# A change to a kernel

A Trainium2 kernel in raw Bass. Each change is traced through the code before it is run; then its result is given, and at the end why.

## The inputs

The reference program's inputs, by name, type and shape:

~~~text
x: float32 [1250, 768]
src: int32 [40000]
dst: int32 [40000]
edge_type_3: int32 [40000]
node_type_3: int32 [1250]
L0_gnn_node_emb: float32 [3, 128]
L0_gnn_w_rel1: float32 [3, 896, 896]
L0_gnn_w_root1: float32 [896, 896]
L0_gnn_b1: float32 [896]
L0_gnn_w_rel2: float32 [3, 896, 768]
L0_gnn_w_root2: float32 [896, 768]
L0_gnn_b2: float32 [768]
L0_gnn_w_rel3: float32 [3, 768, 768]
L0_gnn_w_root3: float32 [768, 768]
L0_gnn_b3: float32 [768]
L0_ffn_router_w: float32 [768, 8]
L0_ffn_wi: float32 [8, 768, 384]
L0_ffn_wo: float32 [8, 384, 768]
L1_gnn_W: float32 [768, 768]
L1_gnn_b: float32 [768]
L1_ffn_norm1_w: float32 [768]
L1_ffn_norm1_b: float32 [768]
L1_ffn_qkv_w: float32 [2304, 768]
L1_ffn_qkv_b: float32 [2304]
L1_ffn_proj_w: float32 [768, 768]
L1_ffn_proj_b: float32 [768]
L1_ffn_norm2_w: float32 [768]
L1_ffn_norm2_b: float32 [768]
L1_ffn_w_gate: float32 [768, 8]
L1_ffn_W1: float32 [8, 768, 384]
L1_ffn_b1: float32 [8, 384]
L1_ffn_W2: float32 [8, 384, 768]
L1_ffn_b2: float32 [8, 768]
~~~

## The kernel

This version passes the check below. Parts that the changes do not touch are left out, as marked.

~~~python
from contextlib import ExitStack
import concourse.bass as bass
from concourse import mybir
F32, F16 = mybir.dt.float32, mybir.dt.float16
I32, U32, U16 = mybir.dt.int32, mybir.dt.uint32, mybir.dt.uint16
ALU = mybir.AluOpType
ACT = mybir.ActivationFunctionType
AX_X = mybir.AxisListType.X
N = 1250
TP = 125
NT = N // TP
D = 768
KD = D // 128
NREL = 3
EP = 125
NBUCKET = NREL * NT
# ... lines 17 to 25 left out
BANKS3 = ((0, 512), (512, 512), (1024, 226))
PICKS = {"m0": 1, "m1": 2}
SLOT_TILES = {tag: (n * N + 127 * EXPERTS) // 128 for tag, n in PICKS.items()}
TABLE_COLS = {tag: n + 1 for tag, n in SLOT_TILES.items()}
# ... lines 30 to 46 stand in the diff
        sems = {}
        def sem(name):
            if name not in sems:
                sems[name] = ctx.enter_context(nc.semaphore(name))
            return sems[name]
        def sb(name, shape, dt=F32, scope=ctx):
            return scope.enter_context(nc.sbuf_tensor(name, shape, dt))
# ... lines 54 to 65 left out
        before = sb("before", [128, 128], F16)
        ones_col = sb("ones_col", [128, 2], F16)
        eye8 = sb("eye8", [128, EXPERTS])
        node_type = sb("node_type", [128, NT], I32)
# ... lines 70 to 75 left out
        soft = sb("soft", [128, NT, EXPERTS])
        share = sb("share", [128, 4, NT])
        recip = sb("recip", [128, 2])
        router32 = sb("router32", [128, KD, EXPERTS])
# ... lines 80 to 86 stand in the diff
        qk_bias = sb("qk_bias", [128, 12])
        b1_cols = sb("b1_cols", [128, EXPERTS * KH])
        mt = ExitStack()
        rows_ring = sb("rows_ring", [128, 3, 2 * D], F16, mt)
# ... lines 91 to 101 left out
        token_slot_i = sb("token_slot_i", [128, 3, 2, NT], I32, mt)
# ... lines 103 to 106 left out
        expert_tiles_i = sb("expert_tiles_i", [128, EXPERTS], I32, mt)
        expert_start = sb("expert_start", [128, EXPERTS + 1], F32, mt)
        expert_start_i = sb("expert_start_i", [128, EXPERTS + 1], I32, mt)
# ... lines 110 to 118 left out
        hT_hi = sb("hT_hi", [128, 7, N], F16)
        hT_lo = sb("hT_lo", [128, 7, N], F16)
        hT_hi_flat, hT_lo_flat = (t[:, :, :].rearrange("p k n -> p (k n)") for t in (hT_hi, hT_lo))
        acc = sb("acc", [128, NT, 896])
# ... lines 123 to 129 stand in the diff
        y = ExitStack()
        y_hi = sb("y_hi", [128, NT, 448], F16, y)
        y_lo = sb("y_lo", [128, NT, 448], F16, y)
        edge = ExitStack()
        pad_records = [sb(f"pad_records{i}", [128, cols, 4], F32, edge) for i, cols in enumerate(TABLE_COLS.values())]
        lane_f = sb("lane_f", [128, EJ], F32, edge)
        tile_f = sb("tile_f", [128, EJ], F32, edge)
        dst1 = sb("dst1", [128, EJ], F32, edge)
        src1 = sb("src1", [128, EJ], F32, edge)
        perm_tile = sb("perm_tile", [128, PERM_RING, ETILES + 1], F16, edge)
        perm_dst = sb("perm_dst", [128, PERM_RING, 128], F16, edge)
        perm_src = sb("perm_src", [128, PERM_RING, 128], F16, edge)
        early = ExitStack()
        early_rows = [[sb(f"early_{q}{r}", [128, NT, 448], F16, early) for q in ("hi", "lo")] for r in range(NREL)]
        early_hi, early_lo = ([e[q] for e in early_rows] for q in range(2))
        early.close()
        e_src = sb("e_src", [128, EJ], I32, edge)
        e_dst = sb("e_dst", [128, EJ], I32, edge)
# ... lines 148 to 157 stand in the diff
        cum = sb("cum", [128, EJ + 1], F32, edge)
        col_i = sb("col_i", [128, EJ], I32, edge)
        col16 = sb("col16", [128, EJ], F16, edge)
        tiles_i = sb("tiles_i", [128, 2], I32, edge)
        tiles_f = sb("tiles_f", [128, 1], F32, edge)
        tiles16 = sb("tiles16", [128, 2], F16, edge)
        first_slot = sb("first_slot", [128, 1], F32, edge)
        slot = sb("slot", [128, 2, EJ], F32, edge)
        slot_i = sb("slot_i", [128, EJ], I32, edge)
        lane_i = sb("lane_i", [128, EJ], I32, edge)
        tile_i = sb("tile_i", [128, EJ], I32, edge)
        edge.close()
        adj_all = sb("adj", [128, NBUCKET * N + 4], F16, y)
        adj = adj_all[:, 0:NBUCKET * N].rearrange("p (b n) -> p b n", n=N)
# ... lines 172 to 182 left out
        gate_t = sb("gate_t", [EXPERTS, N], F32, e1)
# ... lines 184 to 192 left out
        q_a = sb("q_a", [128, 2, N], F16, at)
        k_a = sb("k_a", [128, 2, N], F16, at)
        q_b = sb("q_b", [128, 2, N], F16, at)
        k_b = sb("k_b", [128, 2, N], F16, at)
# ... lines 197 to 200 left out
        ot_hi = sb("ot_hi", [128, N], F16, at)
        ot_lo = sb("ot_lo", [128, N], F16, at)
        at.close()
        ps = ctx.enter_context(nc.psum_tensor("ps", [128, 8, 512], F32))
        x3_dram = nc.dram_tensor("x3_dram", [N, D], F32, kind="Internal").ap()
        early_dram = nc.dram_tensor("early_products", [2 * NREL, 2, TP, NT * 448], F16, kind="Internal").ap()
        rows_dram = nc.dram_tensor("token_rows", [N, 2 * D], F16, kind="Internal").ap()
        table_dram, moe_dram = {}, {}
        for tag, cols_ in TABLE_COLS.items():
            table_dram[tag] = nc.dram_tensor(f"table_{tag}", [128 * cols_, 4], F32, kind="Internal").ap()
            moe_dram[tag] = nc.dram_tensor(f"moe_{tag}", [N + 128 * cols_, D], F32, kind="Internal").ap()
# ... lines 212 to 216 left out
        for L, (K, O, nm) in enumerate(LAYERS):
# ... lines 218 to 221 left out
            for n, (c, r) in enumerate(order):
# ... lines 223 to 240 left out
        def row(reg3, i, lo, hi, parts=TP):
            return reg3[:parts, bass.ds(i, 1), lo:hi].rearrange("p o n -> p (o n)")
        def cols(t2, start, n, parts=128):
            return t2[:parts, bass.ds(start, n)]
# ... lines 245 to 247 left out
        def all_rows(v, c0=0, c1=None):
            v = v.rearrange("(o d) -> o d", o=1)
            return lambda lo, hi: v[:, c0:c1].broadcast_to([hi - lo, v[:, c0:c1].shape[1]])
# ... lines 251 to 257 left out
        def parts_of(L, when):
            for n, (_, c, r, g) in enumerate(s for s in steps if s[0] == L):
# ... lines 260 to 264 left out
        def early_columns(n, m):
            if n < 7:
                return range(PERM * (NT * (n - 1) + m), PERM * (NT * (n - 1) + m + 1))
            first = 6 * NT * PERM
            return range(first + (EJ - first) * m // NT, first + (EJ - first) * (m + 1) // NT)
# ... lines 270 to 284 left out
        def _(sp):
            for t, n in ((e_src, "src"), (e_dst, "dst"), (e_typ, "typ")):
# ... lines 287 to 331 left out
        def _(pool):
# ... lines 333 to 376 left out
            for s in range(NT):
                t = adj[:TP, 2 * NT + s, :]
                pool.wait_ge(sem("adj_first"), s + 1)
                pool.tensor_tensor(t, t, adj[:TP, NT + s, :], ALU.add).then_inc(sem("adj_second"), 1)
            for s in range(NT):
                dg = adj[:TP, 2 * NT + s, s * TP:(s + 1) * TP]
# ... lines 383 to 385 left out
            def move_rows(tag):
                pool.wait_ge(sem("padded"), 32)
                pool.wait_ge(sem("records"), nth(tag))
                for c in range(PICKS[tag]):
                    for m in range(NT):
                        pool.indirect_dma_start(table_dram[tag][:, :],
                                                bass.IndirectOffsetOnAxis(ap=token_addr[:TP, c, m:m + 1], axis=0),
                                                records[:TP, c, m, :], None).then_inc(sem(f"{tag}_records_out"), 16)
                pool.wait_ge(sem(f"{tag}_table"), 1)
                for i, n in enumerate((4, 3, 3)):
                    pool.wait_ge(sem(f"{tag}_rows_out{i}"), PARTS * n)
                pool.nop().then_inc(sem(f"{tag}_out_free"), 2)
                def gather(t):
# ... lines 399 to 402 left out
                    pool.indirect_dma_start(rows_ring[:, t % 3, :], None, rows_dram[:, :],
                                            bass.IndirectOffsetOnAxis(ap=gather_row[:, t:t + 1], axis=0)
# ... lines 405 to 407 left out
                for t in range(SLOT_TILES[tag]):
                    if t + 2 < TABLE_COLS[tag]:
                        gather(t + 2)
                    if t:
                        pool.wait_ge(sem(f"{tag}_scattered"), 16 * t)
                        pool.nop().then_inc(sem(f"{tag}_out_free"), 1)
                    pool.wait_ge(sem(f"{tag}_o_left"), t + 2)
                    pool.wait_ge(sem(f"{tag}_o_right"), t + 2)
                    rows_of_tile = bass.IndirectOffsetOnAxis(ap=scatter_row[:, t:t + 1], axis=0)
# ... lines 417 to 437 left out
        def _(act):
# ... lines 439 to 464 left out
            def load_back(z):
                for q, t in enumerate(early_back_rows(z)):
                    spread(act, lambda lo, hi: t[lo:hi, :, :].rearrange("p m n -> p (m n)"),
                           lambda lo, hi: early_dram[z, q, lo:hi, :], f"early_back{z % 2}")
            def relational(L, when="late"):
                K, O, nm = LAYERS[L]
                Oc = O // 2
                for n, c, r, g, product, aggregation, stored in parts_of(L, when):
# ... lines 473 to 489 left out
                    if product:
                        with act.Fori(0, NT // 2) as i:
                            for u in range(2):
                                act.wait_ge(sem("y_full"), NT * (8 * L + n) + 2 * i + u + 1)
                                act.activation(row(dst, 2 * i + u, 0, Oc), ps[:TP, u, 0:Oc], ACT.Copy
                                               ).then_inc(sem("y_high"), 1)
                        if stored:
                            act.wait_ge(sem("y_free"), 2 + NT * (8 * L + n + 1))
                            for q, t in enumerate((early_hi[r], early_lo[r])):
# ... lines 499 to 502 left out
            act.wait_ge(sem("h0_ready"), 1)
            spread(act, lambda lo, hi: bias_b[lo:hi, 0:896], all_rows(a["b1"]), "bias_in")
            transposed("t0", 7, ACT.Copy)
# ... lines 506 to 520 stand in the diff
            adjacency(9, NBUCKET // 2)
            relational(0)
            for L in (1, 2):
                act.wait_ge(sem("z_free"), 2 + 6 * NT * L)
# ... lines 525 to 545 left out
            def experts(tag):
# ... lines 547 to 551 left out
                def tile(x, t, nxt=lambda *parts: None):
# ... lines 553 to 567 left out
                    act.activation(row(out_ring, t % 2, 0, 384, 128), ps[:, 4, 0:384], ACT.Copy,
                                   scale=slot_gate[:, bass.ds(t, 1)]).then_inc(sem(f"{tag}_o_left"), 1)
                    nxt(3, 4, 5)
                for x in range(EXPERTS):
                    lo = act.value_load(expert_start_i[0:1, x:x + 1], min_val=0, max_val=SLOT_TILES[tag])
                    hi = act.value_load(expert_start_i[0:1, x + 1:x + 2], min_val=1, max_val=SLOT_TILES[tag])
                    with act.Fori(lo, lo + 1) as t:
# ... lines 575 to 578 left out
                    with act.If(lo + 1 < hi):
                        with act.Fori(lo + 1, hi) as t:
                            tile(x, t)
                act.wait_ge(sem(f"{tag}_o_left"), hi + 1)
                act.nop().then_inc(sem(f"{tag}_o_left"), SLOT_TILES[tag])
# ... lines 584 to 598 left out
            for c in range(2):
                if c:
                    act.wait_ge(sem("gz_full"), NT)
                with act.Fori(0, NT // 2) as i:
                    for u in range(2):
                        m = 2 * i + u
                        act.wait_ge(sem("gy_full"), NT * c + m + 1)
                        act.activation(row(y_hi, m, 0, 384), ps[:TP, u, 0:384], ACT.Copy,
                                       scale=dinv[:TP, bass.ds(m, 1)]).then_inc(sem("gy_high"), 1)
# ... lines 608 to 613 left out
            for c in range(2):
                with act.Fori(0, NT // 2) as i:
                    for u in range(2):
                        m = 2 * i + u
                        act.wait_ge(sem("v_biased"), NT * c + m + 1)
                        act.activation(v_parts[:TP, bass.ds(m, 1), 6 * c:6 * c + 6, 0:HD].rearrange("p o h d -> p (o h) d"),
# ... lines 620 to 623 left out
            act.nop().then_inc(sem("exp_done"), 5)
            def queries_keys(j):
                job = 6 * j
                for which in range(2):
                    for c0, w in NODE_COLS:
# ... lines 629 to 632 left out
                        for hh in range(2):
                            P0 = slice(64 * hh, 64 * hh + 64)
                            p, b = ps[P0, (job - 1) % 2, 0:w], qk_bias[P0, 6 * which + j:6 * which + j + 1]
                            act.activation((q_a, k_a)[which][0:64, hh, c0:c0 + w], p, ACT.Identity, bias=b)
                            act.activation(qk32[0:64, hh, 0:w], p, ACT.Identity, bias=b).then_inc(sem("qk_moved"), 1)
            queries_keys(0)
            for j in range(HEADS // 2):
                for h2 in range(2):
# ... lines 641 to 643 left out
                    act.activation(q_b[64:65, h2, 1000:N], ps[64:65, 3 * h2 + 2, 0:250], ACT.Copy,
                                   scale=-1.0).then_inc(sem("max_set"), 1)
                with act.Fori(0, NT // 2) as qc:
# ... lines 647 to 659 left out
                for t, (c0, w) in enumerate(((0, 500), (500, 500), (1000, 250))):
# ... lines 661 to 663 left out
                    act.activation(ot_hi[:, c0:c0 + w], ps[:, 5 + t, 0:w], ACT.Copy).then_inc(sem("ot_high"), 1)
# ... lines 665 to 679 left out
            act.dma_start(whole(out), whole(moe_dram["m1"][0:N, :])).then_inc(sem("stored"), 16)
            act.wait_ge(sem("stored"), 16)
        @block.vector
        def _(dve):
            count = [0]
            def then(ins):
                count[0] += 1
                ins.then_inc(sem("dve_step"), 1)
                dve.wait_ge(sem("dve_step"), count[0])
# ... lines 689 to 691 left out
            def bcast(col, n):
                return col.to_broadcast([TP, NT, n])
            dve.memset(zeros[:, :], 0.0)
            dve.memset(slot[:EP, :, :], 0.0)
            dve.memset(cum[:, 0:1], 0.0)
            dve.wait_ge(sem("iota_ready"), 4)
            then(dve.tensor_scalar(ident[:, :], iota_n[:, :128], pidx[:, 0:1], None, ALU.is_equal))
            dve.memset(one_of[:, :], 1.0)
            dve.tensor_scalar(ident16[:, :], iota_n[:, :128], pidx[:, 0:1], None, ALU.is_equal)
            dve.tensor_scalar(pick_col[:, :], iota_n[:, :184], 60.0, None, ALU.is_equal)
            then(dve.tensor_scalar(before[:, :], iota_n[:, :128], pidx[:, 0:1], None, ALU.is_gt))
            dve.scalar_tensor_tensor(pick_col[:, :], iota_n[:, :184], 124.0, pick_col[:, :], ALU.is_equal, ALU.add)
            dve.scalar_tensor_tensor(pick_row[:, :], ident16[:, 0:64], 128.0, ident16[:, 64:128], ALU.mult, ALU.add)
# ... lines 705 to 716 stand in the diff
            dve.tensor_scalar(src1[:EP, :], src_loc[:EP, :], 1.0, None, ALU.add)
            dve.wait_ge(sem("col_counts"), 1)
            then(dve.tensor_tensor_scan(cum[:124, 1:EJ + 1], ps[:124, 2, 0:EJ], zeros[:124, 0:EJ], 0.0, ALU.add, ALU.add))
            then(dve.tensor_scalar(tiles_i[:124, 0:1], cum[:124, EJ:EJ + 1], 127.0, None, ALU.add))
            then(dve.tensor_scalar(tiles_i[:124, 1:2], tiles_i[:124, 0:1], 7, None, ALU.arith_shift_right))
            then(dve.tensor_scalar(tiles_f[:124, :], tiles_i[:124, 1:2], float(UNIT - 1), 683.0, ALU.add, ALU.mult))
            then(dve.tensor_copy(tiles_i[:124, 0:1], tiles_f[:124, :]))
            then(dve.tensor_scalar(tiles_i[:124, 1:2], tiles_i[:124, 0:1], 11, None, ALU.arith_shift_right))
# ... lines 725 to 731 stand in the diff
            dve.tensor_copy(col16[:124, :], col_i[:124, :]).then_inc(sem("columns_ready"), 1)
            def select(b):
                dve.wait_ge(sem("ranks"), b + 1)
                if b >= 2:
                    dve.wait_ge(sem("rank_used"), b - 1)
# ... lines 737 to 743 stand in the diff
                dve.tensor_copy(tile_f[:EP, :], tile_i[:EP, :])
                then(dve.tensor_copy(lane_f[:EP, :], lane_i[:EP, :]))
                dve.nop().then_inc(sem("slots_ready"), 1)
            def permute(j, k):
                dve.wait_ge(sem("perm_free"), j + 1)
                lane = cols(lane_f, j, 1, EP)
                dve.tensor_scalar(perm_tile[:EP, k, 0:ETILES], iota_n[:EP, :ETILES], cols(tile_f, j, 1, EP), None, ALU.is_equal)
                dve.tensor_scalar(perm_dst[:EP, k, :], iota_n[:EP, :128], lane, cols(dst1, j, 1, EP), ALU.is_equal, ALU.mult)
                dve.tensor_scalar(perm_src[:EP, k, :], iota_n[:EP, :128], lane, cols(src1, j, 1, EP), ALU.is_equal, ALU.mult
# ... lines 753 to 765 left out
            def normalized(dst, m):
                return dve.tensor_scalar(dst, acc[:TP, m, 0:D], meanvar[:TP, m, 0:1], rstd[:TP, m:m + 1],
                                         ALU.subtract, ALU.mult)
            def low_parts(tag, m, K, relu):
                for q, (k0, k1) in enumerate(((0, 4), (4, K))):
# ... lines 771 to 780 left out
            def normalized_transposed(tag, affine=False, pack=None):
# ... lines 782 to 784 left out
                for m in range(NT + 1):
                    if m < NT:
# ... lines 787 to 792 left out
                        if affine:
                            then(ins)
                            then(dve.tensor_tensor(s, s, ln_w[:TP, :], ALU.mult))
# ... lines 796 to 807 left out
            for t in range(3):
                ins = dve.tensor_scalar(share[:TP, t, :], type_f[:TP, :], float(t), None, ALU.is_equal)
# ... lines 810 to 812 left out
            def embed():
                for t in range(3):
                    for m in range(NT):
                        e, row_, one = acc[:TP, m, D:896], bias_b[:TP, 128 * t:128 * (t + 1)], share[:TP, t, m:m + 1]
                        if t == 0:
                            ins = dve.tensor_scalar(e, row_, one, None, ALU.mult)
                        else:
                            ins = dve.scalar_tensor_tensor(e, row_, one, e, ALU.mult, ALU.add)
# ... lines 821 to 827 left out
            def relational(L, when="late"):
# ... lines 829 to 831 left out
                for n, c, r, g, product, aggregation, stored in parts_of(L, when):
                    c0, c1 = c * Oc, (c + 1) * Oc
                    y_hi_, y_lo_ = (early_hi[r], early_lo[r]) if stored else (y_hi, y_lo)
                    def left(m):
                        if r is None:
                            dve.wait_ge(sem("y_full"), NT * (8 * L + n) + m + 1)
                            dve.tensor_tensor(row(acc, m, c0, c1), ps[:TP, m % 2, 0:Oc], bias_b[:TP, c0:c1], ALU.add
                                              ).then_inc(sem("y_free"), 1)
                        else:
                            dve.wait_ge(sem("y_high"), NT * (6 * L + 3 * c + r) + m + 1)
                            dve.tensor_tensor(row(y_lo_, m, 0, Oc), ps[:TP, m % 2, 0:Oc], row(y_hi_, m, 0, Oc), ALU.subtract
                                              ).then_inc(sem("y_free"), 1)
                    if when == "early":
                        for m in range(NT):
                            if n:
                                for j in early_columns(n, m):
# ... lines 848 to 854 stand in the diff
                    elif product:
                        with dve.Fori(0, NT // 2) as i:
                            for u in range(2):
                                m = 2 * i + u
                                if r is None:
                                    dve.wait_ge(sem("y_full"), NT * (8 * L + n) + m + 1)
                                    dve.tensor_tensor(row(acc, m, c0, c1), ps[:TP, u, 0:Oc], bias_b[:TP, c0:c1], ALU.add
                                                      ).then_inc(sem("y_free"), 1)
                                else:
                                    dve.wait_ge(sem("y_high"), NT * (6 * L + 3 * c + r) + m + 1)
                                    dve.tensor_tensor(row(y_lo_, m, 0, Oc), ps[:TP, u, 0:Oc], row(y_hi_, m, 0, Oc), ALU.subtract
                                                      ).then_inc(sem("y_free"), 1)
                    if aggregation:
# ... lines 868 to 870 left out
                        with dve.Fori(0, NT // 2) as i:
                            for u in range(2):
                                m = 2 * i + u
                                dve.wait_ge(sem("z_full"), NT * (6 * L + z) + m + 1)
                                dve.scalar_tensor_tensor(row(acc, m, c0, c1), ps[:TP, 2 + u, 0:Oc],
                                                         row(inv_cnt, m, r, r + 1), row(acc, m, c0, c1),
                                                         ALU.mult, ALU.add).then_inc(sem("z_free"), 1)
                if when == "late":
                    dve.wait_ge(sem("z_free"), 2 + 6 * NT * (L + 1))
            dve.nop().then_inc(sem("y_free"), 2)
            dve.nop().then_inc(sem("z_free"), 2)
            relational(0, "early")
            dve.wait_ge(sem("perm_free"), PERM_RING + EJ)
# ... lines 884 to 904 stand in the diff
            dve.wait_ge(sem("counts"), 1)
            cnt = ps[:TP, 7, 0:NBUCKET].rearrange("p (m r) -> p m r", r=NREL)
            then(dve.tensor_scalar(inv_cnt[:TP, :, :], cnt, 1.0, None, ALU.max))
            then(dve.reciprocal(inv_cnt[:TP, :, :], inv_cnt[:TP, :, :]))
            then(dve.scalar_tensor_tensor(inv_cnt[:TP, :, :], cnt, 1.0, inv_cnt[:TP, :, :], ALU.min, ALU.mult))
# ... lines 910 to 936 left out
            def slots(tag):
# ... lines 938 to 958 left out
                then(dve.tensor_scalar(expert_slot0[:, :], expert_start[:, 0:EXPERTS], 128.0, None, ALU.mult))
# ... lines 960 to 963 left out
                for c in range(picks):
                    then(dve.tensor_tensor(picked_slot[:TP, :, :], chosen[:TP, c, :, :], expert_slot[:TP, :, :], ALU.mult))
# ... lines 966 to 971 left out
                    then(dve.scalar_tensor_tensor(token_addr_f[:TP, c, :], token_addr_f[:TP, c, :], float(TABLE_COLS[tag]),
                                                  tile, ALU.mult, ALU.add))
# ... lines 974 to 980 left out
                dve.nop().then_inc(sem("records"), 1)
# ... lines 982 to 994 left out
            def experts(tag):
# ... lines 996 to 1000 left out
                dve.nop().then_inc(sem(f"{tag}_table"), 1)
                dve.nop().then_inc(sem(f"{tag}_o_left"), 1)
                dve.nop().then_inc(sem(f"{tag}_o_right"), 1)
                tokens_low(tag, 0)
                def tile(t, nxt=lambda *parts: None):
# ... lines 1006 to 1020 left out
                    dve.tensor_scalar(row(out_ring, t % 2, 384, D, 128), ps[:, 5, 0:384], slot_gate[:, bass.ds(t, 1)],
                                      None, ALU.mult).then_inc(sem(f"{tag}_o_right"), 1)
                    nxt(3, 4, 5)
                for x in range(EXPERTS):
                    lo = dve.value_load(expert_start_i[0:1, x:x + 1], min_val=0, max_val=SLOT_TILES[tag])
                    hi = dve.value_load(expert_start_i[0:1, x + 1:x + 2], min_val=1, max_val=SLOT_TILES[tag])
                    with dve.Fori(lo, lo + 1) as t:
# ... lines 1028 to 1035 left out
                dve.nop().then_inc(sem(f"{tag}_o_right"), SLOT_TILES[tag])
# ... lines 1037 to 1057 left out
            dve.nop().then_inc(sem("gy_free"), 2)
            dve.nop().then_inc(sem("gz_free"), 2)
            for c in range(2):
                c0, c1 = 384 * c, 384 * (c + 1)
                with dve.Fori(0, NT // 2) as i:
                    for u in range(2):
                        m = 2 * i + u
                        dve.wait_ge(sem("gy_high"), NT * c + m + 1)
                        dve.scalar_tensor_tensor(row(y_lo, m, 0, 384), ps[:TP, u, 0:384], dinv[:TP, bass.ds(m, 1)],
                                                 row(y_hi, m, 0, 384), ALU.mult, ALU.subtract).then_inc(sem("gy_free"), 1)
                with dve.Fori(0, NT // 2) as i:
                    for u in range(2):
                        m = 2 * i + u
                        dve.wait_ge(sem("gz_full"), NT * c + m + 1)
                        dve.scalar_tensor_tensor(row(acc, m, c0, c1), ps[:TP, 2 + u, 0:384], dinv[:TP, bass.ds(m, 1)],
                                                 row(acc, m, c0, c1), ALU.mult, ALU.add).then_inc(sem("gz_free"), 1)
# ... lines 1074 to 1088 left out
            dve.nop().then_inc(sem("v_low"), 2)
            dve.nop().then_inc(sem("p_low"), 2)
            dve.nop().then_inc(sem("o_free"), 2)
            dve.nop().then_inc(sem("pr_free"), 4)
            dve.nop().then_inc(sem("max_free"), 2)
            for c in range(2):
                with dve.Fori(0, NT // 2) as i:
                    for u in range(2):
# ... lines 1097 to 1103 left out
                        vp = lambda lo, hi: v_parts[:TP, bass.ds(m, 1), 6 * c:6 * c + 6, lo:hi].rearrange("p o h d -> p (o h) d")
                        dve.tensor_tensor(vp(HD + 1, 129), v32.rearrange("p (h d) -> p h d", d=HD), vp(0, HD), ALU.subtract
                                          ).then_inc(sem("v_low"), 1)
            def queries_keys(j):
                job = 6 * j
                for which in range(2):
                    for c0, w in NODE_COLS:
# ... lines 1111 to 1113 left out
                        lo = q_b[0:64, :, c0:c0 + w] if which == 0 else k_a[64:128, :, c0:c0 + w]
                        dup = q_a[64:128, :, c0:c0 + w] if which == 0 else k_b[0:64, :, c0:c0 + w]
                        dve.tensor_copy(dup, hi[0:64, :, c0:c0 + w])
                        dve.tensor_tensor(lo, qk32[0:64, :, 0:w], hi[0:64, :, c0:c0 + w], ALU.subtract
# ... lines 1118 to 1123 left out
            for j in range(HEADS // 2):
                for h2 in range(2):
                    with dve.Fori(0, NT // 2) as i:
                        for u in range(2):
                            t = 2 * i + u
                            dve.wait_ge(sem("max_full"), (2 * j + h2) * NT + t + 1)
                            dve.reduce_max(row_max[:TP, h2, bass.ds(t, 1)],
                                           ps[:TP, 3 * u:3 * u + 3, :].rearrange("p a b -> p (a b)")[:, :N], AX_X
# ... lines 1132 to 1140 left out
                def o_out(qc, h2):
                    n = 10 * j + 2 * qc + h2
                    for u in range(2):
# ... lines 1144 to 1146 left out
                        dve.tensor_scalar(row(o_pair, 2 * qc + u, 64 * h2, 64 * h2 + 64), ps[:TP, 5 + u, 0:HD],
                                          recip[:TP, u:u + 1], None, ALU.mult).then_inc(sem("o_free"), 1)
                p_low_parts(0, 0)
                with dve.Fori(0, NT // 2 - 1) as qc:
# ... lines 1151 to 1159 left out
                for t, (c0, w) in enumerate(((0, 500), (500, 500), (1000, 250))):
                    dve.wait_ge(sem("ot_high"), 3 * j + t + 1)
                    dve.tensor_tensor(ot_lo[:, c0:c0 + w], ps[:, 5 + t, 0:w], ot_hi[:, c0:c0 + w], ALU.subtract
# ... lines 1163 to 1165 left out
                with dve.Fori(0, NT // 2) as i:
                    for u in range(2):
                        m = 2 * i + u
                        for c in range(2):
                            q = 2 * NT * j + 2 * m + c
                            dve.wait_ge(sem("pr_full"), q + 1)
                            av = row(acc, m, 384 * c, 384 * (c + 1))
# ... lines 1173 to 1182 left out
            then(dve.tensor_tensor(share[:TP, 3, :], share[:TP, 1, :], share[:TP, 2, :], ALU.mult))
            for m in range(NT):
                dve.tensor_scalar(gates[:TP, m, :], eye8[:TP, :], top_idx_f[:TP, m, 0:1], share[:TP, 2, m:m + 1],
                                  ALU.is_equal, ALU.mult)
                ins = dve.tensor_scalar(soft[:TP, m, :], eye8[:TP, :], top_idx_f[:TP, m, 1:2], share[:TP, 3, m:m + 1],
                                        ALU.is_equal, ALU.mult)
# ... lines 1189 to 1198 left out
                for c in range(2):
                    dve.wait_ge(sem("gb_full"), 2 * m + c + 1)
                    av = acc[:TP, m, 384 * c:384 * (c + 1)]
                    dve.tensor_tensor(av, ps[:TP, c + 4 * (m % 2), 0:384], av, ALU.add).then_inc(sem("gb_free"), 1)
# ... lines 1203 to 1217 stand in the diff
                if b >= 6:
                    pe.wait_ge(sem("rank_used"), b - 5)
                pe.matmul(p, before[:EP, :EP], mask[:EP, b, :], start=True, stop=False)
                pe.matmul(p, pick_row[:124, b:b + 1].to_broadcast([124, EP]), col16[:124, :],
                          start=False, stop=True).then_inc(sem("ranks"), 1)
            def permute(j, k):
                pe.wait_ge(sem("perm_ready"), j + 1)
                for q, t in enumerate((perm_dst, perm_src)):
                    ins = pe.matmul(ps[:, 2 + q, 0:ETILES], t[:EP, k, :], perm_tile[:EP, k, 0:ETILES],
                                    start=(j == 0), stop=(j == EJ - 1), skip_group_check=True)
                ins.then_inc(sem("perm_free"), 1)
# ... lines 1229 to 1231 left out
            def three(p, xs, ws, first=True, last=True):
                (xh, xl), (wh, wl) = xs, ws
                pe.matmul(p, xh, wh, start=first, stop=False)
                pe.matmul(p, xh, wl, start=False, stop=False)
                return pe.matmul(p, xl, wh, start=False, stop=last)
# ... lines 1237 to 1259 left out
            def node_rows(K, m, w, p, c0=0, c1=None):
# ... lines 1261 to 1265 left out
            def relational(L, when="late"):
                K, O, nm = LAYERS[L]
                Oc = O // 2
                for n, c, r, g, product, aggregation, stored in parts_of(L, when):
                    if product:
                        w = weights(g)
                    if when == "early":
                        for m in range(NT):
# ... lines 1274 to 1280 stand in the diff
                                    permute(j, j % PERM_RING)
                        continue
                    with pe.Fori(0, NT // 2) if product else ExitStack() as i:
                        for u in range(2 if product else 0):
# ... lines 1285 to 1296 left out
                    with pe.Fori(0, NT // 2) as i:
                        for u in range(2):
                            m = 2 * i + u
                            pe.wait_ge(sem("z_free"), NT * (6 * L + z) + m + 1)
                            for s in range(NT):
                                x = cols(adj[:, NT * r + s, :], m * TP, TP, TP)
# ... lines 1303 to 1314 left out
                return ready
            pe.nop().then_inc(sem("perm_free"), PERM_RING)
            transposed("t0", 7, from_acc, normalized)
            relational(0, "early")
# ... lines 1319 to 1346 stand in the diff
                    for s in range(NT):
                        c0 = (NT * r + s) * N + m * TP
                        ins = pe.matmul(ps[:, 7, m * NREL + r:m * NREL + r + 1], adj_all[:TP, c0:c0 + 128],
                                        ones_col[:TP, 0:1], start=(s == 0), stop=(s == NT - 1))
# ... lines 1351 to 1361 left out
            def ranks(tag):
                pe.wait_ge(sem("chosen"), nth(tag))
                flat = chosen16[:TP, :, :].rearrange("p m e -> p (m e)")
                pe.matmul(ps[:TP, 2, 0:NT * EXPERTS], before[:TP, 0:TP], flat, start=True, stop=False)
# ... lines 1366 to 1371 left out
            def turn_tokens(tag, t):
                pe.wait_ge(sem(f"{tag}_gathered"), 16 * (t + 1))
                for k in range(2 * KD):
                    lhs = row(rows_ring, t % 3, 128 * k, 128 * (k + 1), 128)
# ... lines 1376 to 1378 left out
            def experts(tag):
                turn_tokens(tag, 0)
                for x in range(EXPERTS):
# ... lines 1382 to 1387 left out
                    with pe.Fori(lo, hi) as t:
# ... lines 1389 to 1412 left out
                pe.nop().then_inc(sem(f"{tag}_turned"), TABLE_COLS[tag])
# ... lines 1414 to 1418 left out
            for c in range(2):
                w = weights(gcn_pieces[c])
                with pe.Fori(0, NT // 2) as i:
# ... lines 1422 to 1426 left out
                with pe.Fori(0, NT // 2) as i:
                    for u in range(2):
                        m = 2 * i + u
                        pe.wait_ge(sem("gz_free"), NT * c + m + 1)
                        for s in range(NT):
                            x = cols(adj[:, 2 * NT + s, :], m * TP, TP, TP)
# ... lines 1433 to 1436 left out
            for c in range(2):
                w = weights(v_pieces[c])
                with pe.Fori(0, NT // 2) as i:
# ... lines 1440 to 1443 left out
            pe.nop().then_inc(sem("pv_full"), 4)
            pe.wait_ge(sem("v_low"), 2 + 2 * NT)
            def queries_keys(j):
# ... lines 1447 to 1450 left out
                for which in range(2):
                    for c0, w in NODE_COLS:
# ... lines 1453 to 1457 left out
                        for k in range(KD):
                            pe.matmul(p, wh[:, k, f], hT_hi[:, k, c0:c0 + w], start=(k == 0), stop=False)
                            pe.matmul(p, wh[:, k, f], hT_lo[:, k, c0:c0 + w], start=False, stop=False)
                            ins = pe.matmul(p, wl[:, k, f], hT_hi[:, k, c0:c0 + w], start=False, stop=(k == KD - 1))
                        ins.then_inc(sem("qk_full"), 1)
            queries_keys(0)
            for j in range(HEADS // 2):
# ... lines 1465 to 1467 left out
                for h2 in range(2):
                    with pe.Fori(0, NT // 2) as i:
                        for u in range(2):
                            t = 2 * i + u
                            pe.wait_ge(sem("max_free"), (2 * j + h2) * NT + t + 1)
                            for c, (c0, w) in enumerate(BANKS3):
                                ins = pe.matmul(ps[:TP, 3 * u + c, :w], q_a[:, h2, bass.ds(t * TP, TP)],
# ... lines 1475 to 1587 left out
~~~

## The check

Each version is built for the chip and then run in the instruction-level simulator with its race detector on. The run must end, and the outputs must be finite and agree with the reference within bounds. A version can fail by a data race, a semaphore race, a deadlock, NaN or inf, wrong values, a read of memory that it has not written, or a refusal by the build. The simulator fills memory that was never written with NaN and refuses most reads of bytes that still belong to an earlier tile. The race detector takes semaphore waits and drains, with what follows from them, as order. Queue order serves between TensorE's matmuls and transposes, except in the row-tile case below; on another engine it does not order a compute instruction's write after an earlier compute instruction's read, whatever the distance. It also counts as data races, when nothing orders them, two engines on one PSUM bank and 32-partition quadrant, reads included; two matmuls from different row tiles of one tiling mode into one bank and quadrant; and two Pool instructions in which different Q7 cores both read or both write the same 16 partitions, the cores being counted from each operand's start partition. A wait on an engine's compute instruction covers its earlier compute instructions. Most reads of SBUF or PSUM bytes last written under another tensor's name are refused, padding included.

## Change 1, to the kernel above

~~~diff
--- before.py
+++ after.py
@@ -30,17 +30,14 @@
 PACKED_OVER = 4
 SPREAD = ((0, 112), (112, TP))
 PARTS = 16 * len(SPREAD)
-HALF = N // 2
-HALVES = 2 * NBUCKET
 UNIT = 3
 PERM = 5
 PERM_RING = 7
-GROUP = 20
-BANKS2 = ((0, 512), (512, HALF - 512))
+GROUP = 10
 def build(nc, a, out):
     E = a["src"].shape[0]
     EJ = E // EP
-    UNITS = E // (UNIT * 128) + HALVES + 1
+    UNITS = E // (UNIT * 128) + NBUCKET + 1
     ETILES = UNIT * UNITS
     ctx = ExitStack()
     with ctx:
@@ -80,7 +77,7 @@
         router_hi = sb("router_hi", [128, KD, EXPERTS], F16)
         router_lo = sb("router_lo", [128, KD, EXPERTS], F16)
         pidx = sb("pidx", [128, 4])
-        tstart_i = sb("tstart_i", [128, HALVES + 1], I32)
+        tstart_i = sb("tstart_i", [128, NBUCKET + 1], I32)
         wraw = sb("wraw", [128, WMAX])
         whi = sb("whi", [128, 2, WMAX], F16)
         wlo = sb("wlo", [128, 2, WMAX], F16)
@@ -123,7 +120,7 @@
         onehot = ExitStack()
         iota_n = sb("iota_n", [128, N], F16, onehot)
         sorted_f = sb("sorted_f", [128, 2, ETILES], F32, onehot)
-        oh_dst = sb("oh_dst", [128, UNIT, HALF + 1], F16, onehot)
+        oh_dst = sb("oh_dst", [128, UNIT, N], F16, onehot)
         oh_src = sb("oh_src", [128, UNIT, TP + 1], F16, onehot)
         zeros = sb("zeros", [128, 512], F16, onehot)
         onehot.close()
@@ -148,10 +145,8 @@
         e_typ = sb("e_typ", [128, EJ], I32, edge)
         src_tile = sb("src_tile", [128, 2, EJ], I32, edge)
         src_loc = sb("src_loc", [128, EJ], F32, edge)
-        kind = sb("kind", [128, EJ], F32, edge)
-        second_half = sb("second_half", [128, EJ], F32, edge)
         bucket = sb("bucket", [128, EJ], F16, edge)
-        mask = sb("mask", [128, HALVES, EJ], F16, edge)
+        mask = sb("mask", [128, NBUCKET, EJ], F16, edge)
         pick_col = sb("pick_col", [128, 184], F16, edge)
         pick_row = sb("pick_row", [128, 64], F16, edge)
         earlier = sb("earlier", [128, 128], F16, edge)
@@ -506,15 +501,15 @@
             relational(0, "early")
             for r in range(2):
                 act.wait_ge(sem(f"early_out{r}"), 2 * EARLY_STORES)
-            act.nop().then_inc(sem("adj_free"), 4)
+            act.nop().then_inc(sem("adj_free"), 2)
             act.wait_ge(sem("y_full"), 8 * NT)
             load_back(0)
             def adjacency(first, last):
-                with act.Fori(first, last) as bq:
-                    for q in range(4):
-                        act.wait_ge(sem("adj_full"), 4 * bq + q + 1)
-                        act.activation(row(adj, 2 * bq + q // 2, HALF * (q % 2), HALF * (q % 2 + 1)),
-                                       ps[:TP, 2 * q:2 * q + 2, :].rearrange("p a b -> p (a b)")[:, :HALF],
+                with act.Fori(first, last) as bh:
+                    for u in range(2):
+                        act.wait_ge(sem("adj_full"), 2 * bh + u + 1)
+                        act.activation(row(adj, 2 * bh + u, 0, N),
+                                       ps[:TP, 3 * u:3 * u + 3, :].rearrange("p a b -> p (a b)")[:, :N],
                                        ACT.Copy).then_inc(sem("adj_free"), 1)
             adjacency(0, 9)
             act.wait_ge(sem("early_out2"), 2 * EARLY_STORES)
@@ -705,12 +700,10 @@
             for c in range(2):
                 dve.tensor_copy(earlier[:, 64 * c:64 * c + 64], before[:, 0:64])
             dve.wait_ge(sem("edges_in"), 3 * PARTS)
-            dve.tensor_scalar(second_half[:EP, :], e_dst[:EP, :], float(HALF), None, ALU.is_ge)
             then(dve.tensor_scalar(src_tile[:EP, 0, :], e_src[:EP, :], 8389.0, None, ALU.mult))
             then(dve.tensor_scalar(src_tile[:EP, 1, :], src_tile[:EP, 0, :], 20, None, ALU.arith_shift_right))
-            then(dve.scalar_tensor_tensor(kind[:EP, :], e_typ[:EP, :], float(NT), src_tile[:EP, 1, :], ALU.mult, ALU.add))
-            then(dve.scalar_tensor_tensor(bucket[:EP, :], kind[:EP, :], 2.0, second_half[:EP, :], ALU.mult, ALU.add))
-            for b in range(HALVES):
+            then(dve.scalar_tensor_tensor(bucket[:EP, :], e_typ[:EP, :], float(NT), src_tile[:EP, 1, :], ALU.mult, ALU.add))
+            for b in range(NBUCKET):
                 dve.tensor_scalar(mask[:EP, b, :], bucket[:EP, :], float(b), None, ALU.is_equal).then_inc(sem("masks"), 1)
             dve.tensor_scalar(dst1[:EP, :], e_dst[:EP, :], 1.0, None, ALU.add)
             then(dve.scalar_tensor_tensor(src_loc[:EP, :], src_tile[:EP, 1, :], float(-TP), e_src[:EP, :], ALU.mult, ALU.add))
@@ -725,7 +718,7 @@
             dve.tensor_scalar(tiles16[:124, 0:1], tiles_i[:124, 1:2], 1.0, None, ALU.max).then_inc(sem("tiles_ready"), 1)
             dve.wait_ge(sem("starts"), 1)
             then(dve.tensor_scalar(first_slot[:124, :], ps[:124, 3, 0:1], 128.0 * UNIT, None, ALU.mult))
-            dve.tensor_copy(tstart_i[:, :], ps[:, 3, 64:64 + HALVES + 1]).then_inc(sem("starts_ready"), 1)
+            dve.tensor_copy(tstart_i[:, :], ps[:, 3, 64:64 + NBUCKET + 1]).then_inc(sem("starts_ready"), 1)
             then(dve.tensor_scalar(col_i[:124, :], cum[:124, 0:EJ], first_slot[:124, :], None, ALU.add))
             dve.tensor_scalar(col_i[0:64, :], col_i[0:64, :], 7, None, ALU.arith_shift_right)
             then(dve.tensor_scalar(col_i[64:124, :], col_i[64:124, :], 127, None, ALU.bitwise_and))
@@ -737,7 +730,7 @@
                 dve.copy_predicated(slot[:EP, b % 2, :], mask[:EP, b, :].bitcast(U16), ps[:EP, 2 + b % 6, :EJ]
                                     ).then_inc(sem("rank_used"), 1)
             def slots_of_edges():
-                dve.wait_ge(sem("rank_used"), HALVES)
+                dve.wait_ge(sem("rank_used"), NBUCKET)
                 then(dve.tensor_tensor(slot_i[:EP, :], slot[:EP, 0, :], slot[:EP, 1, :], ALU.add))
                 dve.tensor_scalar(tile_i[:EP, :], slot_i[:EP, :], 7, None, ALU.arith_shift_right)
                 then(dve.tensor_scalar(lane_i[:EP, :], slot_i[:EP, :], 127, None, ALU.bitwise_and))
@@ -848,7 +841,7 @@
                                     permute(j, j % PERM_RING)
                             left(m)
                             if n == 0:
-                                for b in range(6 * m, 6 * m + 6):
+                                for b in range(3 * m, 3 * m + 3):
                                     select(b)
                         if n == 0:
                             slots_of_edges()
@@ -884,21 +877,21 @@
             for q in range(2):
                 ins = dve.tensor_scalar(sorted_f[:, q, :], ps[:, 2 + q, 0:ETILES], -1.0, None, ALU.add)
             then(ins)
-            def onehots(t, u, c0):
+            def onehots(t, u):
                 e = UNIT * t + u
                 dve.wait_ge(sem("onehot_free"), e + 1)
                 dve.tensor_scalar(oh_src[:, u, 0:TP], iota_n[:, :TP], sorted_f[:, 1, bass.ds(e, 1)], None, ALU.is_equal)
-                dve.tensor_scalar(oh_dst[:, u, 0:HALF], iota_n[:, c0:c0 + HALF], sorted_f[:, 0, bass.ds(e, 1)],
+                dve.tensor_scalar(oh_dst[:, u, :], iota_n[:, :], sorted_f[:, 0, bass.ds(e, 1)],
                                   None, ALU.is_equal).then_inc(sem("onehot_ready"), 1)
-            with dve.Fori(0, HALVES // GROUP) as bg:
+            with dve.Fori(0, NBUCKET // GROUP) as bg:
                 lo = dve.value_load(tstart_i[0:1, bass.ds(GROUP * bg, 1)], min_val=0, max_val=UNITS - 1)
                 for q in range(GROUP):
                     hi = dve.value_load(tstart_i[0:1, bass.ds(GROUP * bg + q + 1, 1)], min_val=1, max_val=UNITS)
                     with dve.Fori(lo, hi) as t:
                         for u in range(UNIT):
-                            onehots(t, u, HALF * (q % 2))
+                            onehots(t, u)
                     lo = hi
-            dve.wait_ge(sem("adj_full"), HALVES)
+            dve.wait_ge(sem("adj_full"), NBUCKET)
             dve.memset(adj_all[:, NBUCKET * N:], 0.0)
             then(dve.memset(ones_col[:, :], 1.0))
             dve.nop().then_inc(sem("ones_ready"), 1)
@@ -1203,15 +1196,15 @@
             experts("m1")
         @block.tensor
         def _(pe):
-            for b in range(HALVES):
+            for b in range(NBUCKET):
                 pe.wait_ge(sem("masks"), b + 1)
                 ins = pe.matmul(ps[:124, 2, 0:EJ], pick_col[:EP, 60 - b:184 - b], mask[:EP, b, :],
-                                start=(b == 0), stop=(b == HALVES - 1))
+                                start=(b == 0), stop=(b == NBUCKET - 1))
             ins.then_inc(sem("col_counts"), 1)
             pe.wait_ge(sem("tiles_ready"), 1)
-            pe.matmul(ps[:124, 3, 0:1], earlier[:HALVES, 0:124], tiles16[:HALVES, 0:1], start=True, stop=True)
-            pe.matmul(ps[:, 3, 64:64 + HALVES + 1], tiles16[:HALVES, 0:1].to_broadcast([HALVES, 128]),
-                      before[:HALVES, 0:HALVES + 1], start=True, stop=True).then_inc(sem("starts"), 1)
+            pe.matmul(ps[:124, 3, 0:1], earlier[:NBUCKET, 0:124], tiles16[:NBUCKET, 0:1], start=True, stop=True)
+            pe.matmul(ps[:, 3, 64:64 + NBUCKET + 1], tiles16[:NBUCKET, 0:1].to_broadcast([NBUCKET, 128]),
+                      before[:NBUCKET, 0:NBUCKET + 1], start=True, stop=True).then_inc(sem("starts"), 1)
             def rank(b):
                 p = ps[:EP, 2 + b % 6, :EJ]
                 pe.wait_ge(sem("columns_ready"), 1)
@@ -1274,7 +1267,7 @@
                             pe.wait_ge(sem("y_free"), NT * n + m + 1)
                             node_rows(K, m, w, ps[:TP, m % 2, 0:Oc]).then_inc(sem("y_full"), 1)
                             if n == 0:
-                                for b in range(6 * m, 6 * m + 6):
+                                for b in range(3 * m, 3 * m + 3):
                                     rank(b)
                             else:
                                 for j in early_columns(n, m):
@@ -1319,28 +1312,28 @@
             pe.wait_ge(sem("y_free"), 2 + 8 * NT)
             pe.nop().then_inc(sem("onehot_free"), UNIT)
             pe.wait_ge(sem("starts_ready"), 1)
-            with pe.Fori(0, HALVES // GROUP) as bg:
+            with pe.Fori(0, NBUCKET // GROUP) as bg:
                 lo = pe.value_load(tstart_i[0:1, bass.ds(GROUP * bg, 1)], min_val=0, max_val=UNITS - 1)
                 for b in range(GROUP):
-                    q = b % 4
+                    q = b % 2
                     hi = pe.value_load(tstart_i[0:1, bass.ds(GROUP * bg + b + 1, 1)], min_val=1, max_val=UNITS)
                     pe.wait_ge(sem("adj_free"), GROUP * bg + b + 1)
-                    for c, (c0, w) in enumerate(BANKS2):
-                        pe.matmul(ps[:TP, 2 * q + c, :w], zeros[:, :TP], zeros[:, :w], start=True, stop=False,
+                    for c, (c0, w) in enumerate(BANKS3):
+                        pe.matmul(ps[:TP, 3 * q + c, :w], zeros[:, :TP], zeros[:, :w], start=True, stop=False,
                                   skip_group_check=True)
                     with pe.Fori(lo, hi) as t:
                         for v in range(UNIT):
                             pe.wait_ge(sem("onehot_ready"), UNIT * t + v + 1)
-                            for c, (c0, w) in enumerate(BANKS2):
-                                ins = pe.matmul(ps[:TP, 2 * q + c, :w], oh_src[:, v, 0:TP], oh_dst[:, v, c0:c0 + w],
+                            for c, (c0, w) in enumerate(BANKS3):
+                                ins = pe.matmul(ps[:TP, 3 * q + c, :w], oh_src[:, v, 0:TP], oh_dst[:, v, c0:c0 + w],
                                                 start=False, stop=False, skip_group_check=True)
                             ins.then_inc(sem("onehot_free"), 1)
-                    for c in range(2):
-                        ins = pe.matmul(ps[:TP, 2 * q + c, 0:1], zeros[:, :TP], zeros[:, 0:1], start=False, stop=True,
+                    for c in range(3):
+                        ins = pe.matmul(ps[:TP, 3 * q + c, 0:1], zeros[:, :TP], zeros[:, 0:1], start=False, stop=True,
                                         skip_group_check=True)
                     ins.then_inc(sem("adj_full"), 1)
                     lo = hi
-            pe.wait_ge(sem("adj_free"), 4 + HALVES)
+            pe.wait_ge(sem("adj_free"), 2 + NBUCKET)
             pe.wait_ge(sem("ones_ready"), 1)
             for m in range(NT):
                 for r in range(NREL):
~~~

### Trace

1. Hunks in order.
   - Constants: HALVES (60) is replaced by NBUCKET (30), `GROUP` goes 20 to 10, BANKS2 goes, and UNITS shrinks by 30.
   - `tstart_i` goes to 31 columns.
   - `oh_dst` goes to [128, 3, 1250] F16.
   - `kind` and `second_half` go; `mask` has 30 planes.
   - ACT: `adj_free` is primed with 2, and `adjacency` moves whole rows from banks 3u..3u+2.
   - DVE: the bucket is computed without halves, with 30 masks.
   - The `tstart_i` copy, the `rank_used` count, and `select` three per m.
   - DVE `onehots` builds 1250 columns in 3 groups of 10.
   - PE: counts, starts, and `rank` three per m.
   - PE adjacency: `q = b % 2`, banks 3q..3q+2, three closing matmuls, final wait `adj_free` 32.

2. Do the UNITS still suffice? Each bucket takes max(1, ceil(count/384)) units. Over 30 buckets that is at most E//384 + 30, and UNITS is E//384 + 31. `tstart_i[30]`, the total, is within `max_val=UNITS`. The division by 3 through 683 >> 11 stays exact for these tile counts. Closed.

3. Space of the onehot scope. It is closed before `y`, so it lies over `y_hi` and `y_lo`, 8960 B each, 17920 B together. New sum: 2500 + 8·ETILES + 7500 + 756 + 1024 = 11780 + 8·ETILES. ETILES has to fit one bank (`ps[:, 2 + q, 0:ETILES]`), so it is at most 512, giving at most 15876 B. It stays out of `adj`. Closed.

4. Layout of the early rows. `perm_tile` shrinks by 7·90·2 = 1260 B, so the early rows move down. Does `adjacency(0, 9)`, writing buckets 0..17 (45000 B), now reach the r=2 rows before the `early_out2` wait?
   - `early_columns` needs EJ of at least 300, since first = 6·10·5. With EJ = 300, E = 37500 and ETILES = 3·(97+31) = 384.
   - The offset is about 736 (records of 18 and 28 columns, 8 experts) + 4800 + 14·385 = 5390 + 3584 = 14510.
   - The r=2 rows start 35840 further, at about 50350, beyond 45000.
   Closed.

5. Buckets. `bucket = e_typ * NT + src_tile`, 0..29, exact in F16. `mask` for b = 0..29. `pick_col[:, 60 - b:184 - b]` has its ones at columns 60 and 124, so the counts land on partitions b and 64+b, as `pick_row[:, b]` expects (128 at b, 1 at 64+b). Partitions 30..63 and 94..123 get zeros and no weight. `earlier[:30]` and `before[:30, 0:31]` are written. Closed.

6. Starts matmuls. K falls from 60 to 30; both start at partition 0, so both use row tile 0. Both write bank 3 in disjoint columns with start=True; the first is a complete group, and a `first_mm` clears bits and not data, as the Trainium skill's PSUM page states. Closed.

7. Ranks. m = 0 gives b = 0..2, m = 5 gives 15..17, m = 9 gives 27..29. The bank is 2 + b % 6. At b = 6, PE waits for `rank_used` 1, the select of b = 0. `slots_of_edges` waits for 30. Each edge is selected once, into `slot` plane b % 2, and the other plane is 0 from the memset. Closed.

8. Semaphores of the adjacency. `adj_free` starts at 2. Bucket 0 waits 1, bucket 1 waits 2, bucket 2 waits 3 (ACT has moved bucket 0), bucket 29 waits 30 (bucket 27 moved), and the end waits 32 = 2 + 30. `adj_full` reaches 30; ACT's last wait is 2·14 + 1 + 1 = 30 and DVE waits NBUCKET. GROUP is even, so b % 2 agrees with the global parity. Counts are consistent.

9. Operands. BANKS3 sums to 512 + 512 + 226 = 1250, each piece within a bank; zeros has 512 columns. ACT reads 1250 fp32 elements of three adjacent banks, all zeroed and accumulated first. Closed.

10. Who else uses the newly chosen banks when bucket 0 begins? Old bucket 0 used banks 0 and 1; new bucket 0 uses 0, 1 and 2. Bank 2 holds the sorted edge table from `permute`: `pe.matmul(ps[:, 2 + q, 0:ETILES], ...)`. DVE reads it after the early phase: `dve.wait_ge(sem("perm_free"), PERM_RING + EJ)`, then `dve.tensor_scalar(sorted_f[:, q, :], ps[:, 2 + q, 0:ETILES], -1.0, ...)`.
   Is that read ordered before PE's `pe.matmul(ps[:TP, 3 * q + c, :w], zeros..., start=True)` for q = 0, c = 2? PE's waits ahead of it are:
   - `y_free` 2 + 80: met by the last `left(9)` of n = 7, which precedes the `sorted_f` read in DVE order.
   - `starts_ready` 1: from long before, ahead of the ranks.
   - `adj_free` 1: met by ACT's `act.nop().then_inc(sem("adj_free"), 2)` after `early_out0` and `early_out1`, stores of early rows. No printed wait ties these to the `sorted_f` read.
   The nop on `onehot_free` is an increment by PE itself. None of them follows the read.

11. Why the old order held: the first write to bank 2 was bucket 1's zeroing. Bucket 0 has at least one unit, so PE had already passed `pe.wait_ge(sem("onehot_ready"), ...)`, and DVE posts that only after `then(ins)` for `sorted_f`. In the new code the same wait still protects bank 3 (bucket 1, q = 1), but it comes after the zeroing of bank 2.

12. Effect: the zeroing covers partitions 0..124 and columns 0..225 of bank 2, which the DVE read of all 128 partitions and columns 0..ETILES-1 also covers. It is a write after a read on another engine with no wait, and a shared bank and quadrant as well. If PE wins, `sorted_f` plane 0, the destinations, becomes -1 in those columns and edges vanish. PE's path is short: after its last permute it has only these waits, while DVE needs that same permute's completion before it even starts to read. The printed waits leave the pair unordered whichever side wins.

13. Remaining places: `onehot_free` still starts at UNIT and rises once per e, with `oh_dst` slot u reused after e - 3. The tail memset of `adj_all` waits for all 30 buckets. No further fault.

14. Weighing: capacity, counts and values close. The finding is the unordered pair on bank 2, DVE's `sorted_f` read against bucket 0's zeroing matmul. It is present on every schedule, and the detector should report it before any output is compared. The forecast is a data race.

Verdict before the run: it fails with a data race (chance of passing: 4 in 100).

### Result

The version failed with a data race.

~~~text
PsumBankConflict: PSUM bank conflict (core 0): PE WRITE(ps) and the earlier DVE READ(ps) both use PSUM bank 2, partitions 0-31, and nothing orders them: the earlier instruction is DVE instruction #1232 and engine PE is only synchronized with DVE instructions through #1231.
Prior Instruction I-7122 : DVE TensorScalarPtr wait:S[perm_free]>=327 out=[dt.float32@sorted_f_set:[[810, 128], [1, 405]]] in=[dt.float32@ps_set+1024:[[4096, 128], [1, 405]], -1] op0=AluOpType.add reverse0=False op1=AluOpType.bypass reverse1=False apply_transpose=False is_tensor_scalar_addr=False is_scalar_tensor_tensor=False is_tensor_tensor_scan=False negate_second_output=False 
Current Instruction I-17621 :  PE Matmult out=[dt.float32@ps_set+1024:[[4096, 125], [1, 226]]] in=[dt.float16@zeros_set:[[512, 128], [1, 226]], dt.float16@zeros_set:[[512, 128], [1, 125]]] start_tensor_calc=True stop_tensor_calc=False tile_size=(128, 128) tile_position=(0, 0) 
~~~

## Trying a fix

Steps 10 to 12 already found it. The message pairs DVE #1232, the `sorted_f` plane 0 read of bank 2 behind `perm_free` >= 327 (7 + 320), with PE's 226-column zeroing matmul of bucket 0; PE knows DVE only through #1231. PE must wait for that read.

~~~diff
--- before.py
+++ after.py
@@ -878,4 +878,5 @@
                 ins = dve.tensor_scalar(sorted_f[:, q, :], ps[:, 2 + q, 0:ETILES], -1.0, None, ALU.add)
             then(ins)
+            dve.nop().then_inc(sem("starts_ready"), 1)
             def onehots(t, u):
                 e = UNIT * t + u
@@ -1312,5 +1313,5 @@
             pe.wait_ge(sem("y_free"), 2 + 8 * NT)
             pe.nop().then_inc(sem("onehot_free"), UNIT)
-            pe.wait_ge(sem("starts_ready"), 1)
+            pe.wait_ge(sem("starts_ready"), 2)
             with pe.Fori(0, NBUCKET // GROUP) as bg:
                 lo = pe.value_load(tstart_i[0:1, bass.ds(GROUP * bg, 1)], min_val=0, max_val=UNITS - 1)
~~~

The second `starts_ready` increment follows `then(ins)`, so PE's wait for 2 covers both table reads before any zeroing. No cycle arises: DVE's read needs only permutes that PE has already issued. The added increment follows the first on DVE and stands behind `then(ins)`, so a wait for 1 would stay safe. The risk is a further fault in the wider one-hot tiles or in left-out lines that the first stop hid; the printed counts and space totals close. Chance of passing: 88 in 100.

The patched version passed the check.

The run confirms that the second `starts_ready` increment, behind `then(ins)`, orders both table reads before the zeroing; the patched version was not run on a chip. The patch cures the fault and keeps the whole-row buckets. It gives up the overlap of bucket 0's zeroing of banks 0 and 1 with those reads. A wait placed just ahead of the first write to bank 2 would keep that overlap; it would stand inside the loop, and it was not tried.

## Why change 1 failed

The rule comes from the check: two engines on one PSUM bank and 32-partition quadrant need an order, reads included. Before the change, bucket 0's `onehot_ready` waits stood ahead of the first write to bank 2.

A chip is exposed too. The Trainium skill's PSUM page measures `PSUM_COLLISION` and wrong read data for overlapping TensorE and VectorE accesses in one bank and quadrant. Which outcome a chip would show is not run.

The trace in hindsight. Steps 10 and 11 decided it, and they hold: they name the read, the zeroing matmul, the `y_free` wait that falls just short, and the old protection by `onehot_ready`.

Step 4 worked from a lower bound, EJ = 300. The message's `perm_free` count gives EJ = 320 and ETILES = 3 * (104 + 31) = 405. The r=2 rows then start at about 736 + 5120 + 5684 + 3584 + 35840 = 50964, still beyond 45000. Step 3's bound of 512 also holds.

Step 12's remark that PE's path is short rests partly on ACT's store waits, whose stores are left out; the finding does not need it. The patched version's pass shows that the check finds no further fault behind the first one, which bears out the conclusions of steps 2 to 9 and 13 there, left-out lines included.

To carry over. When a change regroups PSUM banks per loop trip, list for each bank its first access in the new loop and the last access, read or write, by another engine from the phase before, then find the wait that orders the two; a wait met inside the first trip comes too late for banks that trip has already zeroed.
